# A change to a kernel

A Trainium2 kernel in raw Bass for eight cores. Each change is traced through the code before it is run; then its result is given, and at the end why.

## The inputs

From the reference program:

~~~python
kernel_name = 'mk_prb_d1_jaxref_1024_ba21f0'
def setup_inputs(seed: int = 0):
    np.random.seed(seed)
    _w = jnp.asarray
    def _L0_attn_setup():
        import jax, jax.numpy as jnp
        import numpy as np
        D_MODEL = 1024
        N_HEADS = 16
        HEAD_DIM = D_MODEL // N_HEADS
        ROPE_BASE = 10000.0
        def _rope_tables(T, dtype=jnp.float32):
            half = HEAD_DIM // 2
            inv_freq = 1.0 / ROPE_BASE ** (jnp.arange(0, HEAD_DIM, 2, dtype=jnp.float32) / HEAD_DIM)
            t = jnp.arange(T, dtype=jnp.float32)
            freqs = jnp.einsum('i,j->ij', t, inv_freq)
            return (jnp.cos(freqs).astype(dtype), jnp.sin(freqs).astype(dtype))
        def _apply_rotary(x, cos, sin):
            B, T, H, D = x.shape
            xr = x.reshape(B, T, H, D // 2, 2)
            x0, x1 = (xr[..., 0], xr[..., 1])
            c = cos[None, :, None, :]
            s = sin[None, :, None, :]
            out = jnp.stack([x0 * c - x1 * s, x0 * s + x1 * c], axis=-1)
            return out.reshape(B, T, H, D)
        key = jax.random.key(seed)
        ks = jax.random.split(key, 5)
        x = jax.random.normal(ks[0], (4, 1024, D_MODEL), dtype=jnp.float32)
        init = 1.0 / np.sqrt(D_MODEL)
        Wq = jax.random.uniform(ks[1], (D_MODEL, D_MODEL), jnp.float32, -init, init)
        Wk = jax.random.uniform(ks[2], (D_MODEL, D_MODEL), jnp.float32, -init, init)
        Wv = jax.random.uniform(ks[3], (D_MODEL, D_MODEL), jnp.float32, -init, init)
        Wo = jax.random.uniform(ks[4], (D_MODEL, D_MODEL), jnp.float32, -init, init)
        return {'x': x, 'Wq': Wq, 'Wk': Wk, 'Wv': Wv, 'Wo': Wo}
    _L0_attn_in = _L0_attn_setup()
    def _L0_ffn_setup():
        import jax, jax.numpy as jnp
        import numpy as np
        EMB_DIM = 1024
        HIDDEN = int(2 / 3 * 4 * EMB_DIM)
        NUM_EXPERTS = 8
        TOP_K = 2
        B, S = (4, 1024)
        key = jax.random.key(seed)
        ks = jax.random.split(key, 5)
        sc = 1.0 / np.sqrt(EMB_DIM)
        sh = 1.0 / np.sqrt(HIDDEN)
        return {'x': jax.random.normal(ks[0], (B, S, EMB_DIM), dtype=jnp.float32), 'Wg': jax.random.normal(ks[1], (NUM_EXPERTS, EMB_DIM), dtype=jnp.float32) * sc, 'W1': jax.random.normal(ks[2], (NUM_EXPERTS, HIDDEN, EMB_DIM), dtype=jnp.float32) * sc, 'W2': jax.random.normal(ks[3], (NUM_EXPERTS, HIDDEN, EMB_DIM), dtype=jnp.float32) * sc, 'W3': jax.random.normal(ks[4], (NUM_EXPERTS, EMB_DIM, HIDDEN), dtype=jnp.float32) * sh}
    _L0_ffn_in = _L0_ffn_setup()
    _d = {
        "L0_attn_x": _L0_attn_in["x"],
        "L0_attn_Wq": _L0_attn_in["Wq"],
        "L0_attn_Wk": _L0_attn_in["Wk"],
        "L0_attn_Wv": _L0_attn_in["Wv"],
        "L0_attn_Wo": _L0_attn_in["Wo"],
        "L0_ffn_Wg": _L0_ffn_in["Wg"],
        "L0_ffn_W1": _L0_ffn_in["W1"],
        "L0_ffn_W2": _L0_ffn_in["W2"],
        "L0_ffn_W3": _L0_ffn_in["W3"],
    }
    _x0 = _d["L0_attn_x"]
    _d["L0_attn_x"] = jax.random.normal(jax.random.fold_in(jax.random.key(seed), 1), (8, 2048, 1024), dtype=_x0.dtype)
    del _x0
    return _d
~~~

## The kernel

This version passes the check below. Parts that the changes do not touch are left out, as marked.

~~~python
import contextlib
import numpy as np
import concourse.bacc as bacc
import concourse.bass as bass
import concourse.mybir as mybir
from concourse.bass_utils import run_bass_kernel_spmd
F32 = mybir.dt.float32
BF16 = mybir.dt.bfloat16
I32 = mybir.dt.int32
AF = mybir.ActivationFunctionType
ALU = mybir.AluOpType
AX = mybir.AxisListType
T = 2048
D = 1024
KC = 8
NB = 16
NT = 4
NHP = 8
E = 8
HCH = 22
EPS = 1e-5
SCALE = 0.125
NBLK = 39
SLOTS = NBLK * 128
NPAIR = 20
NGRP = 5
HG = ((0, 6), (6, 12), (12, 17), (17, 22))
NQUAD = 10
NH = 8
NPT = 10
LAG = 2
# ... lines 32 to 39 stand in the diff
A_V = 98304
A_AO = 131584
A_W = 164352
A_PT = 180736
A_C1 = 190976
# ... lines 45 to 51 stand in the diff
A_W12 = (0, 112640)
A_W3 = ([145408 + c * 8192 for c in range(6)],
        [0, 8192, 16384, 24576, 112640, 120832])
A_SCR = 202752
A_HQ = (194560, 129024, 200704)
A_CMB = 145408
def n_ch(p):
    return (ORDER[p] + 4) // 4 if p < NB else 0
def groups_until(p, h):
    return sum(NH * n_ch(i) for i in range(p)) + h * n_ch(p)
def group_at(g):
    p = sum(groups_until(i, NH) <= g for i in range(NB))
    g -= groups_until(p, 0)
    return p, g // n_ch(p), g % n_ch(p)
def quad_blocks(q):
    return range(q * 4, min(q * 4 + 4, NBLK))
NPAIRS = HCH * NPAIR
NUNIT = 8 * NBLK
CH_HALF = sum(NH * n_ch(q) + 1 for q in range(NB))
GR_HALF = sum(NH * n_ch(q) for q in range(NB))
def build_nc():
    nc = bacc.Bacc("TRN2", target_bir_lowering=False)
    dt = nc.dram_tensor
    x_in = dt("x", [T, D], F32, kind="ExternalInput").ap()
    wqk_l = dt("wqk_l", [2, 128, 8192], F32, kind="ExternalInput").ap()
    wv_l = dt("wv_l", [128, 8192], F32, kind="ExternalInput").ap()
    wo_r = dt("wo_r", [NHP, 128, 1024], F32, kind="ExternalInput").ap()
    wg_r = dt("wg_r", [128, 64], F32, kind="ExternalInput").ap()
    w12_l = dt("w12_l", [HCH, KC, 128, 2048], F32, kind="ExternalInput").ap()
    w3_l = dt("w3_l", [2, HCH, 128, 4096], F32, kind="ExternalInput").ap()
# ... lines 82 to 86 left out
    out = dt("out", [T, D], F32, kind="ExternalOutput").ap()
    xg = dt("xg", [SLOTS, D], BF16).ap()
    hid_d = dt("hid_d", [HCH, 128, SLOTS], BF16).ap()
    y_d = [dt(f"y_d{h}", [SLOTS, 512], F32).ap() for h in range(2)]
    res_d = dt("res_d", [T, D], F32).ap()
    mr_d = dt("mr_d", [2 * NB, NH, 256], BF16).ap()
    w3_b = dt("w3_b", [2, HCH, 128, 4096], BF16).ap()
    with contextlib.ExitStack() as ctx:
# ... lines 95 to 97 left out
        def at(name, shape, dtype, off):
            return nc.alloc_sbuf_tensor_at(name, shape, dtype, offset=base + off)
        xn = at("xn", [128, KC * T], BF16, A_XN)
        xt = [at(f"xt{b}", [128, D], F32, A_QA + b * 4096) for b in range(NB)]
        xnr = at("xnr", [128, NB * D], BF16, A_AO)
        xnf = [at(f"xnf{i}", [128, D], F32, A_PT + i * 4096) for i in range(2)]
        zt = at("zt", [128, D], BF16, A_PT + 8192)
        rt = [at(f"rt{i}", [128, 136], F32, A_TMP + 6144 + i * 544) for i in range(12)]
        rcs = at("rcs", [128, 560], F32, A_TMP + 6144 + 6528)
        bns = at("bns", [128, NB * 12], F32, A_TMP + 6144 + 8768)
        lnst = at("lnst", [128, 128], F32, A_TMP + 6144 + 9536)
        wgr = at("wgr", [128, 64], F32, A_TMP + 6144 + 10048)
        cst = at("cst", [128, 512], F32, A_TMP)
        snt = at("snt", [128, 1024], F32, A_TMP + 2048)
        t1 = at("t1", [128, 1024], F32, A_TMP + 6144)
        t2 = at("t2", [128, 1024], F32, A_TMP + 10240)
        qkr = [at(f"qkr{i}", [128, 1024], BF16, A_TMP + 14336 + i * 2048) for i in range(2)]
        qa = at("qa", [128, NH * T], BF16, A_QA)
# ... lines 116 to 122 stand in the diff
        tri = at("tri_s", [128, 256], BF16, A_C1)
        i128f = at("i128f", [128, 128], F32, A_C1 + 512)
        cmx = at("cmx", [128, 128], F32, A_C1 + 1024)
        nm = at("nm", [128, 32], F32, A_C1 + 1536)
        rinv = at("rinv", [128, 8], F32, A_C1 + 1664)
        mrow = at("mrow", [8, 256], BF16, A_C1 + 1728)
        i128b = at("i128b", [128, 128], BF16, A_KEEP)
# ... lines 130 to 136 stand in the diff
        w12 = [[at(f"w12_{s}_{k}", [128, 2048], BF16, A_W12[s] + k * 4096) for k in range(KC)]
               for s in range(2)]
        sil = [at(f"sil{i}", [128, 256], F32, A_SCR + i * 1024) for i in range(2)]
        hid = [at(f"hid{i}", [128, 256], BF16, A_SCR + 2048 + i * 512) for i in range(4)]
        hst = [at(f"hst{i}", [128, 1024], BF16, A_SCR + 4096 + i * 2048) for i in range(2)]
        w3 = [[at(f"w3_{s}_{c}", [128, 4096], BF16, A_W3[s][c]) for c in range(6)]
              for s in range(2)]
        hq = [at(f"hq{i}", [128, 6 * 512], BF16, A_HQ[i]) for i in range(3)]
        yac = at("yac", [128, NBLK * 512], F32, A_XG)
        ya = [at(f"ya{i}", [128, 512], F32, 135168 + i * 2048) for i in range(2)]
        yb = [at(f"yb{i}", [128, 512], F32, 139264 + i * 2048) for i in range(2)]
        rb = [at(f"rb{i}", [128, 512], F32, (143360, 206848)[i]) for i in range(2)]
        ya2 = [at(f"yat{i}", [128, 512], F32, A_CMB + i * 2048) for i in range(8)]
        yb2 = [at(f"ybt{i}", [128, 512], F32, A_CMB + 16384 + i * 2048) for i in range(8)]
        rb2 = [at(f"rbt{i}", [128, 512], F32, A_CMB + 32768 + i * 2048) for i in range(8)]
        pp = en(nc.psum_tensor("pp", [128, 4096], F32))
        def sem(n):
            return en(nc.semaphore(n))
        c_i128f, c_tri, c_wgr, c_rc = sem("c_i128f"), sem("c_tri"), sem("c_wgr"), sem("c_rc")
# ... lines 156 to 164 stand in the diff
        d_w3 = (sem("d_w30"), sem("d_w31"))
        d_hq = [sem(f"d_hq{i}") for i in range(3)]
        d_y = sem("d_y")
        d_cv = [sem(f"d_cv{i}") for i in range(8)]
        d_g = (sem("d_g0"), sem("d_g1"))
        d_g2 = [sem(f"d_g2{i}") for i in range(8)]
        d_rb = (sem("d_rb0"), sem("d_rb1"))
        d_rb2 = [sem(f"d_rb2{i}") for i in range(8)]
        d_out = (sem("d_out0"), sem("d_out1"))
        d_out2 = [sem(f"d_out2{i}") for i in range(8)]
        g_zero, g_ones = sem("g_zero"), sem("g_ones")
        v_step = sem("v_step")
        v_var, v_xn, v_xnf = sem("v_var"), sem("v_xn"), sem("v_xnf")
        v_mask, v_dm, v_rt = sem("v_mask"), sem("v_dm"), sem("v_rt")
        a_sd, a_xnr, a_xn, a_e2 = sem("a_sd"), sem("a_xnr"), sem("a_xn"), sem("a_e2")
        p_xt, p_gate, p_rank = sem("p_xt"), sem("p_gate"), sem("p_rank")
        p_qk, p_qt, p_v, p_s1, p_s2, p_pv = (sem("p_qk"), sem("p_qt"), sem("p_v"), sem("p_s1"),
                                             sem("p_s2"), sem("p_pv"))
        v_rps, v_rp, v_mx, v_nm, v_ao = sem("v_rps"), sem("v_rp"), sem("v_mx"), sem("v_nm"), sem("v_ao")
        a_qt, a_v, a_ex, a_aot = sem("a_qt"), sem("a_v"), sem("a_ex"), sem("a_aot")
        p_aot, p_wo, v_wo = sem("p_aot"), sem("p_wo"), sem("v_wo")
        p_h, p_tp, a_sil, a_ev, v_hid = sem("p_h"), sem("p_tp"), sem("a_sil"), sem("a_ev"), sem("v_hid")
        p_y, v_y, v_cmb = sem("p_y"), sem("v_y"), sem("v_cmb")
        block = en(nc.Block())
        xn_kt = xn[:].rearrange("p (k t) -> p k t", k=KC)
        qa_ht = qa[:].rearrange("p (h t) -> p h t", h=NH)
        ka_ht = ka[:].rearrange("p (h t) -> p h t", h=NH)
        va_bh = va[:].rearrange("p (b h c) -> p b h c", b=NB, h=16)
        ao_bh = ao[:].rearrange("p (b h c) -> p b h c", b=NB, h=16)
        xgT_ks = xgT[:].rearrange("p (k t) -> p k t", k=KC)
        yac_jn = yac[:].rearrange("p (j n) -> p j n", j=NBLK)
        gate_ps = pp[:, 3584:3712]
# ... lines 197 to 202 stand in the diff
                    e.dma_start(xt[b][:], x_in[b * 128:(b + 1) * 128, :]).then_inc(d_x[g], 16)
                if g == 0:
                    e.dma_start(wgr[:], wg_r).then_inc(c_wgr, 16)
            e.dma_start(rcs[:], rc_in).then_inc(c_rc, 16)
            e.dma_start(cst[:], ct_in).then_inc(c_ct, 16)
            e.dma_start(snt[:], st_in).then_inc(c_st, 16)
            e.wait_ge(g_zero, 1)
            for j in range(NBLK):
                e.dma_start(xg[j * 128:(j + 1) * 128, :], zt[:]).then_inc(d_zero, 16)
            for half in range(2):
# ... lines 213 to 218 stand in the diff
                    e.wait_ge(d_mw, 16 * (half * NB + p + 1))
                    if half == 1 and p == 0:
                        e.wait_ge(d_qz, 16)
                    qb = ORDER[p]
                    e.dma_start(qa_ht[64:66, :, qb * 128:(qb + 1) * 128],
                                mr_d[half * NB + p].rearrange("h (r t) -> r h t", r=2)).then_inc(d_mr[p % 2], 16)
# ... lines 225 to 241 stand in the diff
                    w = min(1024, SLOTS - gi * 1024)
# ... lines 243 to 248 stand in the diff
                    e.wait_ge(d_cv[0], 16 * HG[0][1])
# ... lines 250 to 272 stand in the diff
                e.wait_ge(d_out2[i], 16 * 2)
        @block.gpsimd
        def _(e):
            e.memset(zt[:], 0.0).then_inc(g_zero, 1)
            e.dma_start(i128b[:], i128_in).then_inc(c_i128b, 16)
            e.dma_start(tri[:], tri_in).then_inc(c_tri, 16)
            for i in range(4):
                e.dma_start(wqk[:, i * 2048:(i + 1) * 2048],
                            wqk_l[0, :, i * 2048:(i + 1) * 2048]).then_inc(d_wqk, 16)
            e.wait_ge(v_xn, NB)
            e.wait_ge(a_xnr, NB)
            e.wait_ge(p_xt, NB)
            e.wait_ge(g_zero, 1)
            e.memset(qa[64:128, :].bitcast(F32), 0.0).then_inc(g_ones, 1)
            e.wait_ge(g_ones, 1)
            e.memset(ka[64:128, :].bitcast(F32), ONES2).then_inc(g_ones, 1)
            e.wait_ge(g_ones, 2)
# ... lines 290 to 304 stand in the diff
                e.dma_start(w3_b[h, c], w3_l[h, c]).then_inc(d_cv[h * 4 + gh], 16)
# ... lines 306 to 336 stand in the diff
                    e.wait_ge(p_h, NPAIR * (c - 1))
                for k in range(KC):
                    e.dma_start(w12[c % 2][k][:], w12_l[c, k]).then_inc(d_w12[c % 2], 16)
            e.wait_ge(d_y, 16 * NQUAD)
            e.wait_ge(a_ev, HCH * NGRP)
            for i in range(2):
                e.wait_ge(d_hst[i], 16 * HCH * NGRP // 2)
            for tb in range(NB):
                if tb >= 2:
                    e.wait_ge(d_out[tb % 2], 16 * (tb // 2))
                e.indirect_dma_start(ya[tb % 2][:], None, y_d[0][:, :], bass.IndirectOffsetOnAxis(
                    ap=slots[:, tb:tb + 1], axis=0)).then_inc(d_g[tb % 2], 16)
                e.indirect_dma_start(yb[tb % 2][:], None, y_d[0][:, :], bass.IndirectOffsetOnAxis(
                    ap=slots[:, NB + tb:NB + tb + 1], axis=0)).then_inc(d_g[tb % 2], 16)
            e.wait_ge(p_y, 7 * NBLK)
            e.wait_ge(d_y, 16 * 2 * NQUAD)
            for tb in range(NB):
                if tb >= 8:
# ... lines 355 to 360 left out
        def _(e):
            e.wait_ge(c_i128f, 16)
            e.wait_ge(c_wgr, 16)
            def gate(b):
                e.wait_ge(v_xnf, b + 1)
                for kc in range(KC):
                    r = e.matmul(pp[:, 3584 + b * 8:3592 + b * 8],
                                 xnf[b % 2][:, kc * 128:(kc + 1) * 128],
                                 wgr[:, kc * 8:(kc + 1) * 8], start=kc == 0, stop=kc == KC - 1)
                r.then_inc(p_gate, 1)
            for b in range(NB):
# ... lines 372 to 375 left out
                for kc in range(KC):
# ... lines 377 to 391 left out
            reg_e = [e.alloc_register(f"blk{i}") for i in range(NBLK)]
            e.wait_ge(a_xn, NB)
# ... lines 394 to 397 left out
            def head_transposes(half, b):
                m = half * NB + b
                e.wait_ge(v_rp, m + 1)
# ... lines 401 to 404 left out
                    r = e.transpose(tp[0:64, (i % 8) * 128:(i % 8 + 1) * 128],
                                    qkr[m % 2][:, i * 64:(i + 1) * 64], i128b[:])
                r.then_inc(p_qt, 1)
            def project_qk(half):
                e.wait_ge(d_wqk, 64 * (half + 1))
                for b in range(NB):
                    m = half * NB + b
                    if b >= 2:
                        e.wait_ge(v_rps, m - 1)
                    for n in range(2):
                        o = (m % 2) * 1024 + n * 512
                        for k in range(KC):
                            r = e.matmul(pp[:, o:o + 512],
                                         xn[:, k * T + b * 128:k * T + (b + 1) * 128],
                                         wqk[:, k * 1024 + n * 512:k * 1024 + (n + 1) * 512],
                                         start=k == 0, stop=k == KC - 1)
                    r.then_inc(p_qk, 1)
                    if b > 0:
# ... lines 423 to 429 stand in the diff
                    e.wait_ge(a_v, b - 1)
                for n in range(2):
                    o = (b % 2) * 1024 + n * 512
# ... lines 433 to 439 stand in the diff
                e.reg_load(reg_e[i], tab[0:1, i:i + 1])
            n1 = 0
            n2 = 0
            npv = 0
            e.wait_ge(g_ones, 3)
            e.wait_ge(a_v, NB)
            def scores(p, h, c):
                nonlocal n1
                q = ORDER[p]
                w = min(512, (q + 1) * 128 - c * 512)
                last = c == n_ch(p) - 1
                o = (n1 % 3) * 512
                if n1 >= 3:
                    e.wait_ge(v_mx, n1 - 2)
                r = e.matmul(pp[:, o:o + w], qa_ht[:, h, q * 128:(q + 1) * 128],
                             ka_ht[:, h, c * 512:c * 512 + w], start=True, stop=not last)
                if last:
# ... lines 457 to 524 left out
            e.wait_ge(d_wo, 16 * NHP)
            e.wait_ge(v_mx, 2 * CH_HALF)
            def rows_out(b):
                e.wait_ge(a_aot, b + 1)
                if b >= 2:
                    e.wait_ge(v_wo, 2 * (b - 1))
                for n in range(2):
                    o = (b % 2) * 1024 + n * 512
                    for hp in range(NHP):
                        r = e.matmul(pp[:, o:o + 512], aot[b % 2][:, hp * 128:(hp + 1) * 128],
                                     wo[hp][:, n * 512:(n + 1) * 512],
                                     start=hp == 0, stop=hp == NHP - 1)
                    r.then_inc(p_wo, 1)
            e.wait_ge(a_ex, 2 * GR_HALF)
            for b in range(NB):
                e.wait_ge(v_ao, 4 * NB)
                if b >= 2:
                    e.wait_ge(a_aot, b - 1)
                tp = pp[:, (4 + b % 2) * 512:(5 + b % 2) * 512].bitcast(BF16)
                for hp in range(NHP):
                    r = e.transpose(tp[:, hp * 128:(hp + 1) * 128],
                                    ao[:, b * D + hp * 128:b * D + (hp + 1) * 128], i128b[:])
                r.then_inc(p_aot, 1)
                if b > 0:
                    rows_out(b - 1)
# ... lines 550 to 556 stand in the diff
                if pi % 4 == 0 and g >= 2:
                    e.wait_ge(a_ev, g - 1)
                e.wait_ge(v_hid, n + 1)
                tp = pp[:, (4 + g % 2) * 512:(5 + g % 2) * 512].bitcast(BF16)
                for j in range(min(2, NBLK - pi * 2)):
                    o = (pi % 4) * 256 + j * 128
                    r = e.transpose(tp[:, o:o + 128], hid[n % 4][:, j * 128:(j + 1) * 128], i128b[:])
                r.then_inc(p_tp, 1)
            for n in range(NPAIRS):
                c, pi = n // NPAIR, n % NPAIR
                if pi == 0:
                    e.wait_ge(d_w12[c % 2], 16 * KC * (c // 2 + 1))
                if n >= 4:
# ... lines 570 to 575 stand in the diff
                    po = (n % 4) * 512 + j * 256
                    for k in range(KC):
                        r = e.matmul(pp[:, po:po + 256],
                                     xgT[:, k * SLOTS + i * 128:k * SLOTS + (i + 1) * 128],
                                     w12[c % 2][k][:, bass.ds(v, 256)],
                                     start=k == 0, stop=k == KC - 1)
                r.then_inc(p_h, 1)
                if n >= 2:
                    transposes(n - 2)
            transposes(NPAIRS - 2)
            transposes(NPAIRS - 1)
            e.wait_ge(a_ev, HCH * NGRP)
            e.wait_ge(v_hid, NPAIRS)
            for h in range(2):
                for gh, (c0, c1) in enumerate(HG):
                    s = h * 4 + gh
                    n_prev = sum(HG[t % 4][1] - HG[t % 4][0] for t in range(s % 2, s + 1, 2))
                    e.wait_ge(d_w3[s % 2], 16 * n_prev)
                    for q in range(NQUAD):
                        n_quad = s * NQUAD + q
                        e.wait_ge(d_hq[n_quad % 3], 16 * (n_quad // 3 + 1))
                        for i in quad_blocks(q):
                            u = s * NBLK + i
# ... lines 599 to 601 left out
                            for c in range(c1 - c0):
                                e.compute_val(v * 2 + (base + A_W3[s % 2][c]))
                            bank = u % 6
                            for c in range(c1 - c0):
                                ho = c * 512 + (i % 4) * 128
                                r = e.matmul(pp[:, bank * 512:(bank + 1) * 512],
                                             hq[n_quad % 3][:, ho:ho + 128],
                                             w3[s % 2][c][:, bass.ds(v, 512)],
                                             start=c == 0, stop=c == c1 - c0 - 1)
                            r.then_inc(p_y, 1)
        @block.scalar
        def _(e):
            def rows(b):
                e.wait_ge(v_xn, b + 1)
                e.copy(xnr[:, b * D:(b + 1) * D], xt[b][:]).then_inc(a_xnr, 1)
            def cols(b):
                e.wait_ge(v_xnf, b + 1)
                e.copy(xn_kt[:, :, b * 128:(b + 1) * 128],
                       xnf[b % 2][:].rearrange("p (k t) -> p k t", k=KC)).then_inc(a_xn, 1)
# ... lines 621 to 634 left out
            def head_evicts(half, b):
                m = half * NB + b
                e.wait_ge(p_qt, m + 1)
# ... lines 638 to 642 left out
            for half in range(2):
                if half == 1:
                    e.wait_ge(p_s2, GR_HALF)
                    e.wait_ge(p_s1, CH_HALF)
                for b in range(NB):
                    head_evicts(half, b)
                if half == 0:
                    for b in range(NB):
                        e.wait_ge(p_v, b + 1)
                        o = (b % 2) * 1024
                        e.copy(va_bh[:, b, :, 0:64],
                               pp[:, o:o + 1024].rearrange("p (h c) -> p h c", h=16)).then_inc(a_v, 1)
                for p in range(NB):
                    for h in range(NH):
                        for c in range(n_ch(p)):
                            w = min(512, (ORDER[p] + 1) * 128 - c * 512)
                            e.wait_ge(p_s2, n2 + 1)
                            if n2 >= NPT:
                                e.wait_ge(p_pv, n2 - NPT + 1)
# ... lines 662 to 673 stand in the diff
                if g >= 2:
                    e.wait_ge(d_hst[g % 2], 16 * (g // 2))
                tp = pp[:, (4 + g % 2) * 512:(5 + g % 2) * 512].bitcast(BF16)
                e.copy(hst[g % 2][:, 0:w], tp[:, 0:w]).then_inc(a_ev, 1)
            e.wait_ge(v_wo, 2 * NB)
            for n in range(NPAIRS):
                w = min(2, NBLK - (n % NPAIR) * 2)
                e.wait_ge(p_h, n + 1)
                if n >= 2:
                    e.wait_ge(v_hid, n - 1)
                hv = pp[:, (n % 4) * 512:(n % 4) * 512 + 512].rearrange("p (j s) -> p j s", j=2)
                e.activation(sil[n % 2][:].rearrange("p (j s) -> p j s", j=2)[:, 0:w, :],
                             hv[:, 0:w, 0:128], AF.Silu).then_inc(a_sil, 1)
                if n % 4 == 1 and n >= 5:
                    evict(n // 4 - 1)
            evict(HCH * NGRP - 1)
            def store_y(h, q):
                blks = quad_blocks(q)
                e.wait_ge(v_y, (h * 4 + 3) * NBLK + blks[-1] + 1)
# ... lines 693 to 729 stand in the diff
            for q in range(NQUAD):
                store_y(1, q)
            for tb in range(NB):
                e.wait_ge(v_cmb, NB + tb + 1)
                e.dma_start(out[tb * 128:(tb + 1) * 128, 512:1024], ya2[tb % 8][:]).then_inc(d_out2[tb % 8], 16)
                if tb < 8:
                    e.dma_start(rb2[tb][:], res_d[(tb + 8) * 128:(tb + 9) * 128, 512:1024]
                                ).then_inc(d_rb2[tb], 16)
        @block.vector
        def _(e):
            n_step = 0
            def step(r):
                nonlocal n_step
                n_step += 1
                r.then_inc(v_step, 1)
                e.wait_ge(v_step, n_step)
            mv = lnst[:, 0:32].rearrange("p (b s) -> p b s", s=2)
            def stats(g):
# ... lines 748 to 765 left out
            def gather_cols(b):
                e.wait_ge(p_xt, b + 1)
                if b >= 2:
                    e.wait_ge(p_gate, b - 1)
                    e.wait_ge(a_xn, b - 1)
# ... lines 771 to 788 left out
            e.wait_ge(p_gate, NB)
# ... lines 790 to 824 left out
            for ex in range(1, E):
                step(e.scalar_tensor_tensor(gt[:, 0:NBLK], rcs[0:1, 256:256 + NBLK], st8[0:1, 16 + ex:17 + ex],
                                            gt[:, 0:NBLK], ALU.is_ge, ALU.add))
            e.tensor_scalar(tab[0:1, 0:NBLK], gt[:, 0:NBLK], 256.0, None, ALU.mult).then_inc(v_rt, 1)
# ... lines 829 to 835 left out
            e.wait_ge(a_xn, NB)
            def rope(half):
                for b in range(NB):
# ... lines 839 to 844 left out
                    e.wait_ge(p_qk, m + 1)
# ... lines 846 to 852 left out
                    if m >= 2:
                        e.wait_ge(p_qt, m - 1)
                    e.tensor_tensor(qkr[m % 2][:], t1[:], t2[:], ALU.add).then_inc(v_rp, 1)
                    e.wait_ge(v_rp, m + 1)
# ... lines 857 to 873 left out
                e.wait_ge(p_s1, n1 + 1)
                if half * NB + p >= 1:
                    e.wait_ge(d_mw, 16 * (half * NB + p))
                step(e.tensor_copy(mrow[0:8, 0:128], pp[0:8, o:o + 128]))
                e.tensor_tensor(mrow[0:8, 128:256], pp[0:8, o:o + 128], mrow[0:8, 0:128],
                                ALU.subtract).then_inc(v_mx, 1)
                n1 += 1
            def attended(half, p, s):
                u = (half * NB + p) * 2 + s
                e.wait_ge(p_pv, half * GR_HALF + groups_until(p, s * 4 + 4))
                o = (6 + u % 2) * 512
                ps = pp[:, o:o + 260].rearrange("p (h c) -> p h c", h=4)
                ri = rinv[:, (u % 2) * 4:(u % 2) * 4 + 4]
                if u >= 2:
                    e.wait_ge(v_ao, u - 1)
                step(e.reciprocal(ri, ps[:, :, 64]))
                e.tensor_tensor(ao_bh[:, ORDER[p], half * 8 + s * 4:half * 8 + s * 4 + 4, :], ps[:, :, 0:64],
                                ri.unsqueeze(2).to_broadcast([128, 4, 64]),
                                ALU.mult).then_inc(v_ao, 1)
            for half in range(2):
                rope(half)
                for i in range(-AHEAD, NB):
                    p = i + AHEAD
                    for h in range(NH):
                        if p < NB:
                            maxima(p, h)
                        if h == 0 and 0 < p <= NB:
                            max_rows(half, p - 1)
                        if h == 2 and i > 0:
                            attended(half, i - 1, 1)
                        if h == 6 and i >= 0:
                            attended(half, i, 0)
                    if p < NB:
# ... lines 907 to 913 stand in the diff
                    k = b * 2 + n
# ... lines 915 to 921 stand in the diff
                e.wait_ge(a_sil, n + 1)
                if n >= 4:
                    e.wait_ge(p_tp, n - 3)
                hv = pp[:, (n % 4) * 512:(n % 4) * 512 + 512].rearrange("p (j s) -> p j s", j=2)
                e.tensor_tensor(hid[n % 4][:].rearrange("p (j s) -> p j s", j=2)[:, 0:w, :],
                                sil[n % 2][:].rearrange("p (j s) -> p j s", j=2)[:, 0:w, :],
                                hv[:, 0:w, 128:256], ALU.mult).then_inc(v_hid, 1)
            def combine(tb):
                p = tb % 2
                e.wait_ge(d_rb[p], 16 * (tb // 2 + 1))
                e.wait_ge(d_g[p], 32 * (tb // 2 + 1))
                step(e.scalar_tensor_tensor(ya[p][:], ya[p][:], gts[:, tb:tb + 1], rb[p][:],
                                            ALU.mult, ALU.add))
                e.scalar_tensor_tensor(ya[p][:], yb[p][:], gts[:, 16 + tb:17 + tb], ya[p][:],
                                       ALU.mult, ALU.add).then_inc(v_cmb, 1)
            n_cmb = 0
            for s in range(8):
                for i in range(NBLK):
                    u = s * NBLK + i
                    bank = u % 6
                    yj = yac[:, i * 512:(i + 1) * 512]
                    e.wait_ge(p_y, u + 1)
                    if s == 4:
                        e.wait_ge(d_y, 16 * NQUAD)
                    if s % 4 == 0:
                        e.tensor_copy(yj, pp[:, bank * 512:(bank + 1) * 512]).then_inc(v_y, 1)
                    else:
                        e.wait_ge(v_y, u - NBLK + 1)
# ... lines 950 to 954 left out
            for tb in range(NB):
# ... lines 956 to 960 left out
                e.scalar_tensor_tensor(ya2[p][:], yb2[p][:], gts[:, 16 + tb:17 + tb], ya2[p][:],
                                       ALU.mult, ALU.add).then_inc(v_cmb, 1)
# ... lines 963 to 967 left out
def kernel(L0_attn_x, L0_attn_Wq, L0_attn_Wk, L0_attn_Wv, L0_attn_Wo,
# ... lines 969 to 981 left out
    wv_l = _moving(Wv)
    wo_r = np.ascontiguousarray(Wo.T.reshape(8, 128, 1024))
    wg_r = np.ascontiguousarray(Wg.reshape(8, 8, 128).transpose(2, 1, 0).reshape(128, 64))
    HPAD = HCH * 128
    W1p = np.zeros((E, HPAD, D), np.float32)
    W1p[:, :2730] = W1
    W2p = np.zeros((E, HPAD, D), np.float32)
    W2p[:, :2730] = W2
    W3p = np.zeros((E, D, HPAD), np.float32)
    W3p[:, :, :2730] = W3
    w12 = np.stack([W1p, W2p], 0).reshape(2, E, HCH, 128, 8, 128)
    w12_l = np.ascontiguousarray(w12.transpose(2, 4, 5, 1, 0, 3)).reshape(HCH, 8, 128, 2048)
    w3_l = np.ascontiguousarray(
        W3p.reshape(E, 2, 512, HCH, 128).transpose(1, 3, 4, 0, 2)).reshape(2, HCH, 128, 4096)
# ... lines 996 to 1012 left out
    rc[:, 256:256 + NBLK] = np.arange(NBLK)[None, :]
    rc[:, 304:432] = np.triu(np.ones((128, 128)), 1)
    rc[:, 432:560] = 1.0
    shared = {
        "wqk_l": wqk_l, "wv_l": wv_l, "wo_r": wo_r, "wg_r": wg_r,
        "w12_l": w12_l, "w3_l": w3_l,
# ... lines 1019 to 1024 left out
~~~

## The check

Each version is built for the chip and then run in the instruction-level simulator with its race detector on. The run must end, and the outputs must be finite and agree with the reference within bounds. A version can fail by a data race, a semaphore race, a deadlock, NaN or inf, wrong values, a read of memory that it has not written, or a refusal by the build. The simulator fills memory that was never written with NaN and refuses most reads of bytes that still belong to an earlier tile.

## Change 1, to the kernel above

~~~diff
--- before.py
+++ after.py
@@ -32,8 +32,10 @@
 ONES2 = float(np.array([0x3F803F80], np.uint32).view(np.float32)[0])
 AHEAD = 3
 ORDER = (1, 3, 6, 9, 12, 15, 14, 13, 11, 10, 8, 7, 5, 4, 2, 0)
-NC_EARLY = 12
-NC_HALF = (0, 0, 1, 1, 1, 2, 1, 2, 1, 1, 1, 1, 1, 1, 0, 0)
+NC_EARLY = 8
+NC_MID = 9
+NC_HALF = ((0, 0, 1, 1, 1, 2, 1, 2, 1, 2, 1, 1, 1, 1, 0, 0),
+           (0, 0, 0, 0, 0, 2, 1, 2, 2, 1, 1, 1, 1, 1, 0, 0))
 A_XN = 0
 A_QA = 32768
 A_KA = 65536
@@ -45,7 +47,7 @@
 A_TMP = 193536
 A_KEEP = 211968
 A_END = 212800
-A_XW = 180736
+A_XW = (201216, 205312, 180736, 184832)
 A_RES = 188928
 A_AOT = 197120
 A_XG = 32768
@@ -116,7 +118,8 @@
         ka = at("ka", [128, NH * T], BF16, A_KA)
         va = at("va", [128, NB * 16 * 65], BF16, A_V)
         ao = at("ao", [128, NB * D], BF16, A_AO)
-        wv = at("wv", [128, 8192], BF16, A_AO)
+        wv = [at(f"wv{k}", [128, 1024], BF16, A_PT + k * 2048 if k < 5 else A_AO + (k - 5) * 2048)
+              for k in range(KC)]
         wqk = at("wqk", [128, 8192], BF16, A_W)
         wo = [at(f"wo{i}", [128, D], BF16, A_W + i * 2048) for i in range(NHP)]
         pt = [at(f"pt{i}", [128, 512], BF16, A_PT + i * 1024) for i in range(NPT)]
@@ -130,7 +133,7 @@
         gts = at("gts", [128, 64], F32, A_KEEP + 256)
         slots = at("slots", [128, 32], I32, A_KEEP + 512)
         tab = at("tab", [128, 40], I32, A_KEEP + 640)
-        xw = [at(f"xw{i}", [128, D], F32, A_XW + i * 4096) for i in range(2)]
+        xw = [at(f"xw{i}", [128, D], F32, A_XW[i]) for i in range(4)]
         rs = [at(f"rs{i}", [128, D], F32, A_RES + i * 4096) for i in range(2)]
         aot = [at(f"aot{i}", [128, D], BF16, A_AOT + i * 2048) for i in range(2)]
         xgT = at("xgT", [128, KC * SLOTS], BF16, A_XG)
@@ -156,9 +159,10 @@
         c_ct, c_st, c_i128b = sem("c_ct"), sem("c_st"), sem("c_i128b")
         d_x = [sem(f"d_x{g}") for g in range(4)]
         d_wqk, d_wv = sem("d_wqk"), sem("d_wv")
-        d_wo, d_zero, d_scat, d_xgT = sem("d_wo"), sem("d_zero"), sem("d_scat"), sem("d_xgT")
+        d_wo, d_zero, d_scat = sem("d_wo"), sem("d_zero"), sem("d_scat")
+        d_xgT = [sem(f"d_xgT{r}") for r in range(8)]
         d_mr, d_mw, d_qz = (sem("d_mr0"), sem("d_mr1")), sem("d_mw"), sem("d_qz")
-        d_xw = (sem("d_xw0"), sem("d_xw1"))
+        d_xw = [sem(f"d_xw{i}") for i in range(4)]
         d_res = (sem("d_res0"), sem("d_res1"))
         d_w12 = (sem("d_w120"), sem("d_w121"))
         d_hst = (sem("d_hst0"), sem("d_hst1"))
@@ -197,6 +201,14 @@
         rank_ps = pp[:, 3840:3976]
         @block.sync
         def _(e):
+            def load_hq(n_quad):
+                c0, c1 = HG[n_quad // NQUAD % 4]
+                q = n_quad % NQUAD
+                w = len(quad_blocks(q)) * 128
+                hv = hq[n_quad % 3][:].rearrange("p (c t) -> p c t", c=6)
+                e.dma_start(hv[:, 0:c1 - c0, 0:w],
+                            hid_d[c0:c1, :, q * 512:q * 512 + w].rearrange("c p t -> p c t")
+                            ).then_inc(d_hq[n_quad % 3], 16)
             e.dma_start(i128f[:], i128_in).then_inc(c_i128f, 16)
             for g in range(4):
                 for b in range(g * 4, g * 4 + 4):
@@ -213,6 +225,10 @@
                 if half == 1:
                     e.wait_ge(p_s2, GR_HALF)
                     e.dma_start(qa[64:66, :], qa[66:68, :]).then_inc(d_qz, 16)
+                    e.wait_ge(p_qt, 2 * NB)
+                    e.wait_ge(v_rp, 2 * NB)
+                    for b in range(2):
+                        e.dma_start(xw[b][:], x_in[b * 128:(b + 1) * 128, :]).then_inc(d_xw[b], 16)
                 for p in range(NB):
                     e.wait_ge(v_mx, half * CH_HALF + groups_until(p, NH) + n_ch(p + 1) + p + 1)
                     e.dma_start(mr_d[half * NB + p], mrow[:]).then_inc(d_mw, 16)
@@ -225,17 +241,11 @@
             e.wait_ge(p_pv, 2 * GR_HALF)
             e.wait_ge(d_scat, 16 * 2 * NB)
             e.wait_ge(v_ao, 4 * NB)
-            for b in range(2):
+            for b in range(2, 4):
                 e.dma_start(xw[b][:], x_in[b * 128:(b + 1) * 128, :]).then_inc(d_xw[b], 16)
             for r in range(8):
                 e.dma_start_transpose(xgT_ks[:, :, r * 624:(r + 1) * 624],
-                                      xg[r * 624:(r + 1) * 624, :]).then_inc(d_xgT, 16)
-            for b in range(NB):
-                e.wait_ge(v_wo, 2 * (b + 1))
-                e.dma_start(res_d[b * 128:(b + 1) * 128, :], rs[b % 2][:]).then_inc(d_res[b % 2], 16)
-                if b + 2 < NB:
-                    e.dma_start(xw[b % 2][:],
-                                x_in[(b + 2) * 128:(b + 3) * 128, :]).then_inc(d_xw[b % 2], 16)
+                                      xg[r * 624:(r + 1) * 624, :]).then_inc(d_xgT[r], 16)
             for c in range(HCH):
                 for gi in range(NGRP):
                     g = c * NGRP + gi
@@ -243,6 +253,15 @@
                     e.wait_ge(a_ev, g + 1)
                     e.dma_start(hid_d[c, :, gi * 1024:gi * 1024 + w],
                                 hst[g % 2][:, 0:w]).then_inc(d_hst[g % 2], 16)
+                if c == 10:
+                    for i in range(2):
+                        e.wait_ge(d_hst[i], 16 * (((c + 1) * NGRP + 1 - i) // 2))
+                    load_hq(0)
+                if c == HCH - 2:
+                    e.wait_ge(p_h, NPAIR * (HCH - 1))
+                    e.wait_ge(d_cv[1], 16 * (HG[1][1] - HG[1][0]))
+                    for cc in range(4):
+                        e.dma_start(w3[1][cc][:], w3_b[0, HG[1][0] + cc]).then_inc(d_w3[1], 16)
                 if c == 2:
                     e.wait_ge(d_res[0], 16 * NB // 2)
                     e.wait_ge(d_res[1], 16 * NB // 2)
@@ -250,23 +269,17 @@
                     for cc in range(HG[0][1]):
                         e.dma_start(w3[0][cc][:], w3_b[0, cc]).then_inc(d_w3[0], 16)
             e.wait_ge(p_h, NPAIRS)
-            e.wait_ge(d_hst[0], 16 * HCH * NGRP // 2)
-            e.wait_ge(d_hst[1], 16 * HCH * NGRP // 2)
-            e.wait_ge(d_xgT, 16 * 8)
-            n_quad = 0
-            for h in range(2):
-                for c0, c1 in HG:
-                    for q in range(NQUAD):
-                        w = len(quad_blocks(q)) * 128
-                        ring = n_quad % 3
-                        if n_quad >= 3:
-                            po = n_quad - 3
-                            e.wait_ge(p_y, (po // NQUAD) * NBLK + min((po % NQUAD) * 4 + 4, NBLK))
-                        hv = hq[ring][:].rearrange("p (c t) -> p c t", c=6)
-                        e.dma_start(hv[:, 0:c1 - c0, 0:w],
-                                    hid_d[c0:c1, :, q * 512:q * 512 + w].rearrange("c p t -> p c t")
-                                    ).then_inc(d_hq[ring], 16)
-                        n_quad += 1
+            e.wait_ge(p_tp, NPAIRS)
+            for r in range(8):
+                e.wait_ge(d_xgT[r], 16)
+            for n_quad in range(1, 8 * NQUAD):
+                if n_quad == 3 * NQUAD:
+                    e.wait_ge(d_hst[0], 16 * HCH * NGRP // 2)
+                    e.wait_ge(d_hst[1], 16 * HCH * NGRP // 2)
+                if n_quad >= 3:
+                    po = n_quad - 3
+                    e.wait_ge(p_y, (po // NQUAD) * NBLK + min((po % NQUAD) * 4 + 4, NBLK))
+                load_hq(n_quad)
             for i in range(2):
                 e.wait_ge(d_out[i], 16 * 8)
             for i in range(8):
@@ -290,15 +303,17 @@
             e.memset(va_bh[:, :, :, 64], 1.0).then_inc(g_ones, 1)
             e.wait_ge(v_rt, 1)
             e.wait_ge(d_zero, 16 * NBLK)
+            e.wait_ge(p_gate, NB)
+            e.wait_ge(a_xn, NB)
             for b in range(NB):
                 for k in range(2):
                     e.indirect_dma_start(
                         xg[:, :], bass.IndirectOffsetOnAxis(ap=slots[:, k * NB + b:k * NB + b + 1], axis=0),
                         xnr[:, b * D:(b + 1) * D], None).then_inc(d_scat, 16)
-            e.wait_ge(d_scat, 16 * 2 * NB)
-            for i in range(4):
-                e.dma_start(wv[:, i * 2048:(i + 1) * 2048],
-                            wv_l[:, i * 2048:(i + 1) * 2048]).then_inc(d_wv, 16)
+                e.wait_ge(d_scat, 16 * 2 * (b + 1))
+                if b == 2:
+                    for k in range(KC):
+                        e.dma_start(wv[k][:], wv_l[:, k * 1024:(k + 1) * 1024]).then_inc(d_wv, 16)
             def cast_w3(m):
                 h, c = m // HCH, m % HCH
                 gh = sum(c >= c1 for _, c1 in HG)
@@ -306,31 +321,33 @@
             m = 0
             for half in range(2):
                 if half == 0:
-                    for _ in range(NC_EARLY):
-                        cast_w3(m)
-                        m += 1
                     e.wait_ge(p_qk, NB)
                     for i in range(4):
                         e.dma_start(wqk[:, i * 2048:(i + 1) * 2048],
                                     wqk_l[1, :, i * 2048:(i + 1) * 2048]).then_inc(d_wqk, 16)
+                    for _ in range(NC_EARLY):
+                        cast_w3(m)
+                        m += 1
                 else:
                     e.wait_ge(p_s2, GR_HALF)
-                    for _ in range(2 * HCH - NC_EARLY - 2 * sum(NC_HALF)):
+                    for _ in range(NC_MID):
                         cast_w3(m)
                         m += 1
+                    e.wait_ge(p_qk, 2 * NB)
+                    e.wait_ge(p_v, NB)
                 for p in range(NB):
-                    if NC_HALF[p] > 0:
+                    if half == 1 or NC_HALF[half][p] > 0:
                         pm = min(p + 2, NB - 1)
                         e.wait_ge(d_mr[pm % 2], 16 * (half * NB // 2 + pm // 2 + 1))
-                    for _ in range(NC_HALF[p]):
+                    if half == 1 and p == 2:
+                        for i in range(NHP):
+                            e.dma_start(wo[i][:], wo_r[i]).then_inc(d_wo, 16)
+                    if half == 1 and p in (3, 4):
+                        for k in range((p - 3) * 4, (p - 2) * 4):
+                            e.dma_start(w12[0][k][:], w12_l[0, k]).then_inc(d_w12[0], 16)
+                    for _ in range(NC_HALF[half][p]):
                         cast_w3(m)
                         m += 1
-            e.wait_ge(p_qk, 2 * NB)
-            e.wait_ge(p_v, NB)
-            for i in range(NHP):
-                e.dma_start(wo[i][:], wo_r[i]).then_inc(d_wo, 16)
-            for k in range(KC):
-                e.dma_start(w12[0][k][:], w12_l[0, k]).then_inc(d_w12[0], 16)
             e.wait_ge(p_wo, 2 * NB)
             for c in range(1, HCH):
                 if c >= 2:
@@ -423,7 +440,7 @@
                         head_transposes(half, b - 1)
                 head_transposes(half, NB - 1)
             project_qk(0)
-            e.wait_ge(d_wv, 64)
+            e.wait_ge(d_wv, 16 * KC)
             e.wait_ge(v_rps, NB)
             for b in range(NB):
                 if b >= 2:
@@ -433,7 +450,7 @@
                     for k in range(KC):
                         r = e.matmul(pp[:, o:o + 512],
                                      xn[:, k * T + b * 128:k * T + (b + 1) * 128],
-                                     wv[:, k * 1024 + n * 512:k * 1024 + (n + 1) * 512],
+                                     wv[k][:, n * 512:(n + 1) * 512],
                                      start=k == 0, stop=k == KC - 1)
                 r.then_inc(p_v, 1)
             for i in range(NBLK):
@@ -550,7 +567,6 @@
             rows_out(NB - 1)
             e.wait_ge(v_wo, 2 * NB)
             e.wait_ge(a_aot, NB)
-            e.wait_ge(d_xgT, 16 * 8)
             def transposes(n):
                 c, pi = n // NPAIR, n % NPAIR
                 g = n // 4
@@ -570,6 +586,8 @@
                     e.wait_ge(v_hid, n - 3)
                 for j in range(min(2, NBLK - pi * 2)):
                     i = pi * 2 + j
+                    if c == 0:
+                        e.wait_ge(d_xgT[((i + 1) * 128 - 1) // 624], 16)
                     v = e.snap(reg_e[i], min_val=0, max_val=1792)
                     for k in range(KC):
                         e.compute_val(v * 2 + (base + A_W12[c % 2] + k * 4096))
@@ -662,12 +680,21 @@
                             o = (3 + n2 % 3) * 512
                             e.activation(pt[n2 % NPT][:, 0:w], pp[:, o:o + w], AF.Exp).then_inc(a_ex, 1)
                             n2 += 1
+            def rows_done(b):
+                e.wait_ge(v_wo, 2 * (b + 1))
+                e.dma_start(res_d[b * 128:(b + 1) * 128, :], rs[b % 2][:]).then_inc(d_res[b % 2], 16)
+                if b + 4 < NB:
+                    e.dma_start(xw[b % 4][:],
+                                x_in[(b + 4) * 128:(b + 5) * 128, :]).then_inc(d_xw[b % 4], 16)
             for b in range(NB):
                 e.wait_ge(p_aot, b + 1)
                 if b >= 2:
                     e.wait_ge(p_wo, 2 * (b - 1))
                 tp = pp[:, (4 + b % 2) * 512:(5 + b % 2) * 512].bitcast(BF16)
                 e.copy(aot[b % 2][:], tp).then_inc(a_aot, 1)
+                if b > 0:
+                    rows_done(b - 1)
+            rows_done(NB - 1)
             def evict(g):
                 w = min(1024, SLOTS - (g % NGRP) * 1024)
                 e.wait_ge(p_tp, g * 4 + 4)
@@ -693,37 +720,39 @@
                 e.dma_start(y_d[h][blks[0] * 128:(blks[-1] + 1) * 128, :]
                             .rearrange("(j p) n -> p j n", p=128),
                             yac_jn[:, blks[0]:blks[-1] + 1, :]).then_inc(d_y, 16)
-            def load_w3(i):
+            def load_w3(i, cc):
                 h, (c0, c1) = i // 4, HG[i % 4]
-                e.wait_ge(d_cv[i], 16 * (c1 - c0))
-                for cc in range(c0, c1):
-                    e.dma_start(w3[i % 2][cc - c0][:], w3_b[h, cc]).then_inc(d_w3[i % 2], 16)
+                if cc < c1 - c0:
+                    e.wait_ge(d_cv[i], 16 * (c1 - c0))
+                    e.dma_start(w3[i % 2][cc][:], w3_b[h, c0 + cc]).then_inc(d_w3[i % 2], 16)
+            def res_half(tb):
+                e.dma_start(rb[tb % 2][:], res_d[tb * 128:(tb + 1) * 128, 0:512]).then_inc(d_rb[tb % 2], 16)
+            def out_half(tb):
+                e.wait_ge(v_cmb, tb + 1)
+                e.dma_start(out[tb * 128:(tb + 1) * 128, 0:512], ya[tb % 2][:]).then_inc(d_out[tb % 2], 16)
             e.wait_ge(p_h, NPAIRS)
+            for cc in range(4, 6):
+                load_w3(1, cc)
             e.wait_ge(a_ev, HCH * NGRP)
             for i in range(2):
                 e.wait_ge(d_hst[i], 16 * HCH * NGRP // 2)
-            load_w3(1)
-            for i in range(2, 5):
-                e.wait_ge(p_y, (i - 1) * NBLK)
-                load_w3(i)
-            for q in range(NQUAD):
-                store_y(0, q)
-            e.wait_ge(p_y, 4 * NBLK)
-            load_w3(5)
-            for tb in range(NB):
-                if tb == 8:
-                    e.wait_ge(p_y, 5 * NBLK)
-                    load_w3(6)
-                if tb >= 2:
-                    e.wait_ge(v_cmb, tb - 1)
-                    e.dma_start(out[(tb - 2) * 128:(tb - 1) * 128, 0:512],
-                                ya[tb % 2][:]).then_inc(d_out[tb % 2], 16)
-                e.dma_start(rb[tb % 2][:], res_d[tb * 128:(tb + 1) * 128, 0:512]).then_inc(d_rb[tb % 2], 16)
-            for tb in (14, 15):
-                e.wait_ge(v_cmb, tb + 1)
-                e.dma_start(out[tb * 128:(tb + 1) * 128, 0:512], ya[tb % 2][:]).then_inc(d_out[tb % 2], 16)
-            e.wait_ge(p_y, 6 * NBLK)
-            load_w3(7)
+            for s in range(1, 7):
+                if s in (4, 5):
+                    for tb in (0, 1) if s == 4 else ():
+                        res_half(tb)
+                for i in range(NBLK):
+                    if i % 5 == 0 and i <= 25:
+                        e.wait_ge(p_y, s * NBLK + i)
+                        load_w3(s + 1, i // 5)
+                    if s == 3 and i % 4 == 3:
+                        store_y(0, i // 4)
+                    if s in (4, 5) and i >= 13 and (i - 13) * 2 % 7 < 2:
+                        tb = (s - 4) * 8 + (i - 13) * 2 // 7
+                        out_half(tb)
+                        if tb + 2 < NB:
+                            res_half(tb + 2)
+                if s == 3:
+                    store_y(0, NQUAD - 1)
             e.wait_ge(p_y, 7 * NBLK)
             for tb in range(8):
                 e.dma_start(rb2[tb][:], res_d[tb * 128:(tb + 1) * 128, 512:1024]).then_inc(d_rb2[tb], 16)
@@ -907,7 +936,7 @@
                         neg_max(p)
                 attended(half, NB - 1, 1)
             for b in range(NB):
-                e.wait_ge(d_xw[b % 2], 16 * (b // 2 + 1))
+                e.wait_ge(d_xw[b % 4], 16 * (b // 4 + 1))
                 if b >= 2:
                     e.wait_ge(d_res[b % 2], 16 * (b // 2))
                 for n in range(2):
@@ -915,7 +944,7 @@
                     o = (b % 2) * 1024 + n * 512
                     e.wait_ge(p_wo, k + 1)
                     e.tensor_tensor(rs[b % 2][:, n * 512:(n + 1) * 512],
-                                    xw[b % 2][:, n * 512:(n + 1) * 512],
+                                    xw[b % 4][:, n * 512:(n + 1) * 512],
                                     pp[:, o:o + 512], ALU.add).then_inc(v_wo, 1)
             for n in range(NPAIRS):
                 w = min(2, NBLK - (n % NPAIR) * 2)
~~~

### Trace

1. Hunks in order.
 - Constants: `NC_EARLY` 8, `NC_MID` 9, two-row `NC_HALF`, four `A_XW` addresses.
 - `wv` becomes eight 2048-byte tiles in `A_PT` and `A_AO`; `xw` becomes four; `d_xgT` and `d_xw` become lists.
 - Sync: `load_hq` helper, early `xw[0..1]`, later `xw[2..3]`, res stores removed, early `load_hq(0)` and w3 slot 1 tiles, quad loop from 1.
 - GpSimd: waits on `p_gate`, `a_xn`; scatter waits per block; `wv` loaded after block 2; casts, `wo` and `w12[0]` moved.
 - PE: `d_wv` 128, `wv[k]`, per-slice `d_xgT`.
 - Scalar: `rows_done`, `load_w3(i, cc)`, interleaved stores and halves.
 - Vector: `xw[b % 4]`, `d_xw[b % 4]`.

2. Cast counts. Row 0 of `NC_HALF` sums to 15, row 1 to 12; 8 + 9 + 15 + 12 = 44 = 2 × 22. Every `d_cv` group fills.

3. `wv[0..4]` covers 180736 to 190976, over `xnf` (8192 bytes) and `zt` (2048 bytes). Are they still being read? `wait_ge(p_gate, NB)` and `wait_ge(a_xn, NB)` cover both `xnf` readers, and `d_zero` at 16·39 covers `zt`. `pt` takes those bytes later: scalar passes `wait_ge(p_v, b + 1)` for all 16 blocks before its first Exp, so every `wv` read is over.

4. `wv[5..7]` covers 131584 to 137728, which is `xnr` blocks 0, 1 and 2. The loads stand under `if b == 2:` after `wait_ge(d_scat, 16 * 2 * 3)`, so those three blocks have been scattered. PE waits 16·8 = 128 for eight DMAs. The load itself is sound.

5. What did the removed wait also order? Before, all 32 scatters finished, then `wv` was loaded, then PE waited `d_wv`. So every later consumer of `p_v` followed every scatter read of `xnr`. Now `d_wv` vouches only for b = 0, 1, 2. Scatters b = 3 to 15 are issued after the `wv` DMAs.
 `ao` lies at `A_AO` too, and its block b has the same 2048 bytes as `xnr` block b. `attended(0, 1, s)` writes `ao_bh[:, ORDER[1], ...]`, block 3, bytes 137728 to 139776. The scatter at b = 3 reads exactly `xnr[:, 3 * D:4 * D]`.

6. Does another chain put that scatter before the write? `attended` waits `p_pv` and `v_ao`. `p_pv` rests on scores, Exp, `a_v`, `g_ones` 3 and the mr rows. `g_ones` 3 precedes the scatters. The mr rows come from sync, whose printed `d_scat` wait stands after half 1. After the scatters, GpSimd signals `d_wqk` (128, needed by `project_qk(1)`) and `d_cv` (read far later); neither gates half 0. The wait `d_scat >= 32*(b+1)` holds GpSimd only. Some PE and vector lines are left out, but no printed line orders `ao` block 3 after scatter 3. Blocks 6, 9, 12, 15 follow with the same exposure. This one stays open.

7. Early `xw[0..1]`, 201216 to 209408, lies over `t1`, `t2` and `qkr[0]`. Sync waits `p_qt` and `v_rp` at 2·NB, so rope and the transposes have ended. Could that wait block? Rope of half 1 precedes its maxima and needs nothing sync issues later. `sil`, `hid` and `hst` reuse the bytes only after scalar's `wait_ge(v_wo, 2 * NB)`.

8. `xw` ring: b = 0 to 3 come from sync, b + 4 from `rows_done(b)` after `v_wo` 2(b+1). Vector at b = 15 wants 64 on `d_xw[3]`, from loads 3, 7, 11, 15. Scalar at b waits `v_wo` 2b, supplied by `rows_out(b-1)`, which PE issues after transpose b; no cycle there.

9. `wo` and `w12[0]` moved into half 1: `p_qk` 2·NB and `p_v` NB precede them, so `wqk` and `xn` are dead.

10. xgT slices: block 4 covers columns 512 to 639, slices 0 and 1. It waits slice 1; slice 0 was awaited by block 0. Block 38 waits slice 7.

11. `load_hq(0)` after c = 10: 55 stores, 28 and 27 per ring, match `(55 + 1 - i) // 2`. Do quads 1 to 29 read unfinished `hid_d`? They reach c = 16. `p_tp` at `NPAIRS` needs `a_ev` 108, so `evict(107)` ran after store 105. Stores through c = 20 landed. Quad 30 waits for the rest.

12. w3 slot 1: four tiles on sync over `w12[0]` after `p_h` 420, which ends c = 20, the last even chunk. Two more come after `p_h` `NPAIRS`; six make 96. Later loads at i = 0, 5, ..., 25 with s = 1 to 6 overwrite only the slot that s−1 finished.

13. `store_y(0, q)` fires at i = 3, 7, ..., 35 and once more after the loop: ten. `res_half` and `out_half` hit i = 13, 17, 20, 24, 27, 31, 34, 38, eight per s. The vector's combine positions are left out, so their match cannot be checked. `res_d` reads follow sync's `d_res` waits at c = 2 through later `d_hst` stores.

14. Weighing: counts, addresses and moved loads close. The standing fault is step 5, vector writing `ao` block 3 against a scatter DMA reading `xnr` block 3, with nothing printed ordering them. By likely timing the scatter ends far earlier, so values would hold; a detector that follows semaphores would report it in half 0. The omitted lines leave some chance of a hidden order. The forecast is a data race.

Verdict before the run: it fails with a data race (chance of passing: 36 in 100).

### Result

The version failed with a data race.

~~~text
RaceCondition: Single-core race (core 0)
WRITE(ao_95) without proper synchronization with prior op READ(xnr_66) that updates d_scat to 128, but this WRITE only waited on d_scat >= 96. The prior op is SDMA packets on SWDGE queue 0 (qPoolDynamic) engines 0,1,2,3,4,5,6,7,8,9,10,11,12,13,14,15 (#21 on engine 0).
Prior Instruction I-896 :  PL DMACopy out=[dt.bfloat16@xg_set:[[1024, 4992], [1, 1024]]] in=[dt.bfloat16@xnr_66_set+3072:[[16384, 128], [1, 1024]], dt.int32@slots_131_set+19:[[32, 128], [1, 1]], R[Pool_last_index_894]] queue=qPoolDynamic mode=Copy oob_is_err=True cce_op=AluOpType.bypass single_packet=False ant_dge_precooked=False  update:S[d_scat]+=16
Current Instruction I-49327 : DVE TensorTensor wait:S[v_step]>=55 out=[dt.bfloat16@ao_95_set+3072:[[16384, 128], [1, 256]]] in=[dt.float32@pp_set+3072:[[4096, 128], [65, 4], [1, 64]], dt.float32@rinv_127_set:[[8, 128], [1, 4], [0, 64]]] op=AluOpType.mult  update:S[v_ao]++1
~~~

## Trying a fix

Step 5 found it: xnr_66 at +3072, with slots_131 at +19, is the second scatter of b = 3, reaching d_scat 128; ao_95 at +3072 is `ao` block 3, ordered only after 96. `attended` must wait for its own block's scatters, covering blocks 6, 9 and later too.

~~~diff
--- before.py
+++ after.py
@@ -911,4 +911,6 @@
                 u = (half * NB + p) * 2 + s
                 e.wait_ge(p_pv, half * GR_HALF + groups_until(p, s * 4 + 4))
+                if half == 0:
+                    e.wait_ge(d_scat, 32 * (ORDER[p] + 1))
                 o = (6 + u % 2) * 512
                 ps = pp[:, o:o + 260].rearrange("p (h c) -> p h c", h=4)
~~~

Each half 0 write of `ao` block b now follows both scatters of block b. GpSimd waits after every block, so later `d_scat` increments follow the counted ones. The scatters need nothing from `attended`, so no cycle arises. Half 1 inherits the order on the vector engine. The remaining risk is a second fault that the first hid, most likely around the left-out combine positions or the moved loads. Chance of passing: 84 in 100.

The patched version passed the check.

The run confirms that per-block waits on `d_scat` in `attended` close the race and that the check finds no second fault behind it, though it was not run on a chip. The patch cures the fault with only the order needed: each half 0 write waits for its own block's scatters. A full wait on PE before its first `p_v` would also serve, with more order.

## Why change 1 failed

The rule: a compute engine may rewrite a DMA's source when the write is ordered after the DMA's full semaphore count, by its own wait or through a chain of waits on other semaphores. The Trainium skill's page "DMA: Bandwidth & Descriptors" makes the full count the completion signal. Before the change, the full wait ahead of the `wv` loads carried that order through `d_wv` and `p_v` to `attended`. Nothing orders the pair on a chip either; the write probably comes much later, so actual damage looks unlikely, but no timing is shown.

The trace in hindsight. Steps 5 and 6 decided it: they name block 3, the bytes and the missing chain. Step 13 is loose on one count: `out_half` runs eight times in each of s = 4 and 5, while `if tb + 2 < NB` lets only six `res_half` calls through in s = 5, so `res_half` runs 2 + 8 + 6 = 16 times.

Step 6 rested partly on left-out PE and vector lines; the message settles that doubt. Step 13 left the combine positions open; the pass of the patched version suggests that they agree, though their lines remain unseen. Step 14's timing remark is likewise a guess that no run tested.

To carry over. When a load is moved ahead of the rest of a DMA loop, list every later write that relied on the load's semaphore to vouch for the whole loop, including writes by other engines to buffers aliased on the DMA's source.
